# A change to a kernel

A Trainium2 kernel in raw Bass. Each change is traced through the code before it is run; then its result is given, and at the end why.

## The inputs

From the reference program:

~~~python
kernel_name = 'mk_macaron_d1_jaxref_r4_0318c1'
_drawn_inputs = setup_inputs
def setup_inputs(seed: int=0):
    np.random.seed(seed)
    _w = jnp.asarray
    def _L0_attn_setup():
        import jax, jax.numpy as jnp
        import numpy as np
        NUM_HEADS = 16
        ROPE_BASE = 10000.0
        QK_GAIN_INIT = 12.0
        EPS = 1e-06
        ROPE_MASK = jnp.asarray(np.tile([1.0, 0.0], NUM_HEADS // 2), dtype=jnp.float32)
        def _rope_cos_sin(seqlen, head_dim, dtype):
            half = head_dim // 2
            inv_freq = ROPE_BASE ** (-jnp.arange(0, half, dtype=jnp.float32) / half)
            theta = jnp.arange(seqlen, dtype=jnp.float32)[:, None] * inv_freq[None, :]
            return (jnp.cos(theta).astype(dtype), jnp.sin(theta).astype(dtype))
        def _apply_rope(t, cos, sin):
            d2 = t.shape[-1] // 2
            t1, t2 = (t[..., :d2], t[..., d2:])
            c = cos[None, :, None, :]
            s = sin[None, :, None, :]
            return jnp.concatenate([t1 * c - t2 * s, t1 * s + t2 * c], axis=-1)
        def _unit_norm(t):
            return t * jax.lax.rsqrt(jnp.sum(t * t, axis=-1, keepdims=True) + EPS)
        key = jax.random.key(seed)
        k0, k1, k2 = jax.random.split(key, 3)
        B, S, Dm = (2, 512, 512)
        x = jax.random.normal(k0, (B, S, Dm), dtype=jnp.float32)
        w_qkv = jax.random.normal(k1, (Dm, 3 * Dm), dtype=jnp.float32) * Dm ** (-0.5)
        w_out = jax.random.normal(k2, (Dm, Dm), dtype=jnp.float32) * Dm ** (-0.5)
        q_gain = jnp.full((NUM_HEADS,), QK_GAIN_INIT, dtype=jnp.float32)
        return {'x': x, 'w_qkv': w_qkv, 'w_out': w_out, 'q_gain': q_gain}
    _L0_attn_in = _L0_attn_setup()
    def _L0_ffn_setup():
        import jax, jax.numpy as jnp
        import numpy as np
        DIM_IN = 512
        DIM_HIDDEN = 2048
        key = jax.random.key(seed)
        k_x, k_g, k_u, k_d = jax.random.split(key, 4)
        s_in = 1.0 / np.sqrt(DIM_IN)
        s_hid = 1.0 / np.sqrt(DIM_HIDDEN)
        x = jax.random.normal(k_x, (4, 512, DIM_IN), dtype=jnp.float32)
        w_gate = jax.random.uniform(k_g, (DIM_HIDDEN, DIM_IN), jnp.float32, -s_in, s_in)
        w_up = jax.random.uniform(k_u, (DIM_HIDDEN, DIM_IN), jnp.float32, -s_in, s_in)
        w_down = jax.random.uniform(k_d, (DIM_IN, DIM_HIDDEN), jnp.float32, -s_hid, s_hid)
        return {'x': x, 'w_gate': w_gate, 'w_up': w_up, 'w_down': w_down}
    _L0_ffn_in = _L0_ffn_setup()
    _d = {'L0_attn_x': _L0_attn_in['x'], 'L0_attn_w_qkv': _L0_attn_in['w_qkv'], 'L0_attn_w_out': _L0_attn_in['w_out'], 'L0_attn_q_gain': _L0_attn_in['q_gain'], 'L0_ffn_w_gate': _L0_ffn_in['w_gate'], 'L0_ffn_w_up': _L0_ffn_in['w_up'], 'L0_ffn_w_down': _L0_ffn_in['w_down']}
    _x0 = _d['L0_attn_x']
    _d['L0_attn_x'] = jax.random.normal(jax.random.fold_in(jax.random.key(seed), 1), (8, 512, 512), dtype=_x0.dtype)
    del _x0
    return _d
def setup_inputs(seed=0):
    import zlib
    import numpy as np
    out = dict(_drawn_inputs(seed))
    spreads = {'L0_attn_q_gain': (12.0, 0.2)}
    factors = {}
    for name, (base, spread) in spreads.items():
        noise = np.random.default_rng([zlib.crc32(name.encode()), seed]).standard_normal(out[name].shape)
        drawn = base * np.exp(spread * noise) if base else spread * noise
        out[name] = jnp.asarray(drawn.astype(out[name].dtype))
    for name, factor in factors.items():
        out[name] = (out[name] * factor).astype(out[name].dtype)
    return out
~~~

## The kernel

This version passes the check below. Parts that the changes do not touch are left out, as marked.

~~~python
import concourse.bass as bass
from concourse import mybir
from concourse.alu_op_type import AluOpType as ALU
ACT = mybir.ActivationFunctionType
AX_X = mybir.AxisListType.X
RMAX = bass.bass_isa.ReduceOp.max
F32, F16, BF16, I32 = mybir.dt.float32, mybir.dt.float16, mybir.dt.bfloat16, mybir.dt.int32
P = 128
B, S, D, H = 8, 512, 512, 16
HD = D // H
HID = 2048
KC = D // P
TT = S // P
HC = HID // P
HH = H // 2
TH = S // 2
QKV_UNITS = ((1, 2, 2, 3, 2), (1, 2, 2, 3, 3))
GH = 4
# ... lines 19 to 28 left out
def build(nc, x, w_qkv, w_out, q_gain, w_gate, w_up, w_down, rope, out):
    def sb(name, cols, dt):
        return nc.alloc_sbuf_tensor(name, [P, cols], dt)
    WG = sb("WG", 2 * KC * HID, F16)[:, :].rearrange("p (s k n) -> p s k n", s=2, k=KC)
    WU = sb("WU", 2 * KC * HID, F16)[:, :].rearrange("p (s k n) -> p s k n", s=2, k=KC)
    WD = sb("WD", 2 * HC * D, F16)[:, :].rearrange("p (s k n) -> p s k n", s=2, k=HC)
    WQ = sb("WQ", 2 * KC * 3 * D, F16)[:, :].rearrange("p (s k n) -> p s k n", s=2, k=KC)
    WO = sb("WO", 2 * KC * D, F16)[:, :].rearrange("p (s k n) -> p s k n", s=2, k=KC)
    at, place = 0, {}
    for name, words in (("xa", TT * D), ("xt", KC * S), ("ffn", 2 * TH + 2 * TH), ("xn", D), ("qt", HH * S // 2),
                        ("kt", HH * S // 2), ("xb", TT * D), ("v", TT * HH * VW // 2), ("work", 3332),
                        ("yt", S * 2), ("xt2", KC * S)):
# ... lines 41 to 43 left out
    def words(name, first=0, n=None):
        a, size = place[name]
        n = size - first if n is None else n
        assert first + n <= size
        return arena[:, a + first:a + first + n]
    def halves(name, first=0, n=None):
# ... lines 50 to 55 stand in the diff
    QT = halves("qt").rearrange("p (h n) -> p h n", h=HH)
    KT = halves("kt").rearrange("p (h n) -> p h n", h=HH)
    V = halves("v").rearrange("p (t h c) -> p t h c", t=TT, h=HH)
    P32 = words("work", 0, SW)
# ... lines 60 to 67 left out
    fH = [words("ffn", TH * i, TH) for i in range(2)]
    HP = [[halves("ffn", 2 * TH + TH * q + TH // 2 * i, TH // 2) for q in range(2)] for i in range(2)]
    RAW = [arena[:, 2048 * (i + 1):2048 * (i + 2)].rearrange("p (i d) -> p i d", i=4) for i in range(4)]
    WD32 = arena[:, 2048:2048 + HC * D]
    assert place["v"][0] >= 2048 + HC * D and at - KC * 3 * D >= place["work"][0]
    RAWQ = arena[:, at - KC * 3 * D:at].rearrange("p (k n) -> p k n", k=KC)
    WDflat, WQflat = WD.rearrange("p s k n -> p (s k n)").bitcast(F32), WQ.rearrange("p s k n -> p (s k n)").bitcast(F32)
    RAWD = [WDflat[:, HID * i:HID * (i + 1)] for i in range(4)]
    RAWO = WQflat[:, 0:KC * D]
# ... lines 77 to 97 left out
    unscale = sb("unscale", 4, F32)
# ... lines 99 to 109 left out
    carrier = sb("carrier", 3 * TT, F32)
    lnbias = sb("lnbias", 1, F32)
    psum = nc.alloc_psum_tensor("psum", [P, 8 * 512], F32)
    def ps(b, a=0, n=512):
        return psum[:, b * 512 + a:b * 512 + a + n]
    def ps16(b):
        return psum[:, b * 512:(b + 1) * 512].bitcast(F16)
    def turn_bank(u, t):
        return 2 if t % 2 and u != 2 else 3
# ... lines 119 to 122 left out
    names = """c_in raw0 raw1 raw2 raw3 down_in qkv_in out_in c_made wscaled wsent w_tr w_hi w_lo
        dn_tr dn_st gmax_in gmax_all scales wd_hi wd_lo sel_done pro_hi pro_lo dve_pro pool_pro
        x_in0 x_in1 stored0 stored1 x1_done x2_done out_ready var_ready rstd_ready xn_done xt_ps xt_hi xt_lo
# ... lines 126 to 129 left out
    s = {n: nc.alloc_semaphore(n) for n in names.split()}
    def per(eng, it, ahead):
        def wait(name, n, k, batch=0):
            eng.wait_ge(s[name], it * n + (ahead + batch) * n + k)
# ... lines 134 to 152 stand in the diff
        gate, up = ([[(name,) + steps[j]] for name in ("gate", "up")] if j < n else ([], []))
        units = [gate, up, down] if down and down[0][2] == HC else [down, gate, up]
        if 1 <= j <= n:
            units[0] = units[0] + [("gated",) + steps[j - 1]]
            units[1] = units[1] + [("parts",) + steps[j - 1]]
        if down and down[0][2] % HC == HC - 1:
            units[2] = units[2] + [("residual", down[0][1], down[0][2] // HC)]
        if j >= n:
            units = [sum(units, [])]
        return [u for u in units if u]
    def order(fill):
# ... lines 164 to 182 stand in the diff
            point()
        late = {0: [("stats", 0, 2)], 1: [("norm", 0, 2), ("turn", 0, 2), ("stats", 0, 3)],
# ... lines 185 to 195 stand in the diff
        pieces = sum(units, [])
        def some(n=1):
            for _ in range(n):
# ... lines 199 to 201 left out
        o += [("stats", 1, 2), ("stats", 1, 3)]
        some(1)
        for hf in range(2):
            turns = []
            for t in range(TT + 1):
                if t < TT:
                    o.append(("qkv", hf, t))
                o += turns
                turns = []
                if t:
                    o.append(("unit", hf, t - 1))
                if hf == 0 and t == 0:
                    o += [("norm", 1, 2), ("turn", 1, 2), ("norm", 1, 3), ("split", 1, 2)]
                if t < TT:
                    o.append(("qkv out", hf, t))
                else:
                    some(2)
                if t == 0:
                    o += [("y turn", 0, 1)] if hf else []
                    some()
                    o += [] if hf else [("turn", 1, 3), ("split", 1, 3)]
                if t:
                    o.append(("stack", hf, t - 1))
# ... lines 225 to 233 stand in the diff
                if h == GH - 1:
                    o.append(("maxima", hf, 0))
                some()
            o.append(("max rows", hf, 0))
            some()
            for h in range(HH):
                o.append(("scores", hf, h))
                if h:
                    o += [("values", hf, h - 1), ("y out", hf, h - 1)]
                o.append(("exp", hf, h))
                some()
                if h == GH + 1:
                    o.append(("y turn", hf, 0))
                if h < GH:
                    some()
                    o += [("scores max", hf, GH + h), ("row max", hf, GH + h)]
                    if h == GH - 1:
                        o.append(("maxima", hf, 1))
# ... lines 252 to 263 left out
        o += [("out part", 0, 1), ("y turn", 1, 1), ("out part", 0, 2), ("out", 0, 0), ("out residual", 0, 0), ("stats", 2, 0),
              ("out", 0, 1), ("out residual", 0, 1), ("norm", 2, 0), ("out", 0, 2), ("stats", 2, 1),
              ("out part", 0, 3), ("turn", 2, 0), ("norm", 2, 1), ("out residual", 0, 2), ("split", 2, 0),
              ("out", 0, 3), ("turn", 2, 1), ("out residual", 0, 3), ("split", 2, 1), ("stats", 2, 2), ("stats", 2, 3)]
        return o
    def run(stages, fill):
        for name, a, b in order(fill):
            if name in stages:
                stages[name](a, b)
    with nc.Block() as block:
        @block.sync
        def _(sp):
            def half_of(batch, th):
                return batch[th * TH:(th + 1) * TH, :].rearrange("(t p) d -> p t d", p=P)
            sp.dma_start(ropev, rope.rearrange("(t p) c -> p t c", p=P)).then_inc(s["c_in"], 16)
            sp.dma_start(gain[:, 0:H], q_gain.rearrange("(a n) -> a n", a=1).broadcast_to([P, H])).then_inc(s["c_in"], 16)
            for j in range(8):
                w = (w_gate if j < 4 else w_up)[(j % 4) * 512:(j % 4 + 1) * 512, :]
                if j >= 4:
                    sp.wait_ge(s["w_tr"], j - 3)
                sp.dma_start(RAW[j % 4], w.rearrange("(i p) d -> p i d", p=P)).then_inc(s[f"raw{j % 4}"], 16)
                if j >= 4:
                    t = j - 4
                    sp.dma_start(RAWD[t], w_down[t * P:(t + 1) * P, :]).then_inc(s["down_in"], 16)
            sp.dma_start(RAWQ, w_qkv.rearrange("(k p) n -> p k n", p=P)).then_inc(s["qkv_in"], 16)
# ... lines 289 to 304 stand in the diff
        def _(pool):
            n = [0]
            def link(ins):
# ... lines 308 to 315 left out
            for m in (ident, ident16, identb):
                link(nc.gpsimd.affine_select(out=m[:, :], in_=m[:, :], compare_op=ALU.not_equal, fill=1.0,
                                             base=0, pattern=[[-1, P]], channel_multiplier=1))
            link(nc.gpsimd.affine_select(out=maskq[:, :], in_=maskq[:, :], compare_op=ALU.is_ge, fill=MASKED,
                                         base=0, pattern=[[-1, P]], channel_multiplier=1))
            nc.gpsimd.affine_select(out=maskk[:, :], in_=maskk[:, :], compare_op=ALU.is_ge, fill=MASKED,
                                    base=0, pattern=[[1, P]], channel_multiplier=-1).then_inc(s["c_made"], 1)
            pool.wait_ge(s["gmax_in"], 1)
            nc.gpsimd.partition_all_reduce(gall[:, 0:1], gmax[:, 0:1], P, RMAX).then_inc(s["gmax_all"], 1)
            def batch(it, ahead, fill):
# ... lines 326 to 332 stand in the diff
                    wait("ssq_ready", 8, i + 1)
                    nc.gpsimd.tensor_tensor(rn[:, c], ss2[:, c], mhalf[:, :], ALU.pow).then_inc(s["r_ready"], 1)
                def rotate(hf, t):
                    i = hf * TT + t
                    wait("qn_done", 8, i + 1)
                    ev = qn[t % 2].rearrange("p (e o c) -> p e o c", o=2, c=HD)[:, :, 0, :]
                    U = ropeU.rearrange("p (e c) -> p e c", c=HD)
                    W = ropeV.rearrange("p (e c) -> p e c", c=HD)
                    hw = HD // 2
                    def table(a, w):
                        return ropev[:, t, a:a + w].unsqueeze(1).broadcast_to([P, HH, w])
                    nc.gpsimd.tensor_tensor(U, ev, table(0, HD), ALU.mult)
                    nc.gpsimd.tensor_tensor(W[:, :, 0:hw], ev[:, :, hw:HD], table(HD, hw), ALU.mult)
                    turns[0] += 1
                    nc.gpsimd.tensor_tensor(W[:, :, hw:HD], ev[:, :, 0:hw], table(HD + hw, hw), ALU.mult).then_inc(s["pool_chain"], 1)
                    wait("pool_chain", 8, turns[0])
                    nc.gpsimd.tensor_tensor(ev, U, W, ALU.add).then_inc(s["rope_done"], 1)
                def scales(*_):
                    pool.wait_ge(s["gmax_in"], 3)
                    nc.gpsimd.partition_all_reduce(gall[:, 1:3], gmax[:, 1:3], P, RMAX).then_inc(s["gmax_all"], 1)
                def pickers(*_):
                    pool.wait_ge(s["wd_lo"], 4)
                    pool.wait_ge(s["gmax_all"], 2)
                    kr = KT[ST:ST + MR, :, :]
                    krv = kr.rearrange("p (a g) n -> p a g n", g=GH)
                    link(nc.gpsimd.memset(kr, 4096.0))
                    link(nc.gpsimd.affine_select(out=krv, in_=krv, compare_op=ALU.is_ge, fill=0.0, base=0,
                                                 pattern=[[0, 2], [-2, GH], [0, S]], channel_multiplier=1))
                    nc.gpsimd.affine_select(out=krv, in_=krv, compare_op=ALU.is_ge, fill=0.0, base=1,
# ... lines 362 to 370 stand in the diff
                act.wait_ge(s["wsent"], j + 1)
                for i in range(4):
                    c, r = 4 * j + i, RAW[j % 4][:, i, :]
                    ins = nc.scalar.activation(r, r, ACT.Copy, scale=wscale[:, c:c + 1])
                ins.then_inc(s["wscaled"], 1)
            scale_rows(0)
            for j in range(8):
# ... lines 378 to 381 left out
                for k in range(KC):
                    nc.scalar.activation(W[:, 0, k, (j % 4) * 512:(j % 4 + 1) * 512], ps((j % 2) * 4 + k), ACT.Copy).then_inc(s["w_hi"], 1)
            act.wait_ge(s["scales"], 1)
            for q in range(4):
                nc.scalar.activation(WD[:, 0, 4 * q:4 * q + 4, :], WD32[:, 2048 * q:2048 * (q + 1)].rearrange("p (k n) -> p k n", n=D),
                                     ACT.Copy, scale=gscale[:, 0:1]).then_inc(s["wd_hi"], 1)
            def batch(it, ahead, fill):
# ... lines 389 to 399 stand in the diff
                    if t >= 2:
                        wait("st_lo", 8, i - 1)
                    nc.scalar.activation(qn[b2], ps(0), ACT.Square, scale=unscale[:, 1:2]).then_inc(s["sq_done"], 1)
                    nc.scalar.activation(qs[b2], ps(0), ACT.Copy, scale=unscale[:, 1:2]).then_inc(s["qs_done"], 1)
                    wait("v_ps", 8, i + 1)
                    nc.scalar.activation(V[:, t, :, HD:2 * HD], ps(1, 0, 256).rearrange("p (h c) -> p h c", c=HD),
                                         ACT.Copy, scale=2.0 ** -17).then_inc(s["vhi_done"], 1)
                def stack(hf, t):
# ... lines 408 to 412 left out
                    nc.scalar.activation(STK[:, :, 0:HD], q3, ACT.Copy)
                    nc.scalar.activation(STK[:, 0:HH, HD:2 * HD], q3[:, 0:HH, :], ACT.Copy)
                    nc.scalar.activation(STK[:, HH:2 * HH, 2 * HD:ST], q3[:, HH:2 * HH, :], ACT.Copy).then_inc(s["st_hi"], 1)
                def stack_out(hf, t):
                    wait("qt_ps", 8, hf * TT + t + 1)
                    nc.scalar.activation(QT[0:ST, :, t * P:(t + 1) * P], ps16(2)[0:ST, :].rearrange("p (h n) -> p h n", h=HH),
                                         ACT.Copy).then_inc(s["qt_ev"], 1)
                def max_rows(hf, g):
                    wait("mt_ps", 4, hf * 2 + g + 1)
                    nc.scalar.activation(QT[ST:ST + MR, g * GH, :], ps16(3)[ST:ST + MR, 0:S], ACT.Copy).then_inc(s["mt_copied"], 1)
                def exp(hf, h):
# ... lines 424 to 431 left out
                    for c in PCOLS:
                        nc.scalar.activation(PHI[:, c], ps(0, 0, SW)[:, c], ACT.Exp, bias=lnbias[:, 0:1],
                                             scale=hscale[:, k:k + 1]).then_inc(s["phi_done"], 1)
                def y_turn(hf, g):
                    k = hf * 2 + g
                    wait("yt_ps", 4, k + 1)
                    nc.scalar.activation(YT[hf][:, 0, g, :], ps(3), ACT.Copy).then_inc(s["yt_hi"], 1)
                def gated(f, i):
                    step("gu_ps", f, i)
                    step("h_lo", f, i, 2)
                    nc.scalar.activation(fH[i % 2], ps(4 + i % 2, 0, TH), ACT.Tanh, scale=tscale[:, i % HC:i % HC + 1]).then_inc(s["tanh_done"], 1)
                def parts(f, i):
                    step("gated", f, i)
                    step("down_done", f, i, 2)
                    nc.scalar.activation(HP[i % 2][0], fH[i % 2], ACT.Copy).then_inc(s["h_hi"], 1)
                def weights(out_, k):
                    if out_:
                        act.wait_ge(s["scales"], 2)
                        nc.scalar.activation(WO[:, 0], RAWO.rearrange("p (k n) -> p k n", k=KC), ACT.Copy, scale=gscale[:, 2:3]).then_inc(s["pro_hi"], 1)
                    else:
                        act.wait_ge(s["pro_lo"], 1)
                        nc.scalar.activation(WQ[:, 0, k], RAWQ[:, k], ACT.Copy, scale=gscale[:, 1:2]).then_inc(s["pro_hi"], 1)
# ... lines 454 to 463 stand in the diff
            n = [0]
            def link(ins):
                n[0] += 1
# ... lines 467 to 473 left out
            g0, g1, g2, g3, g4 = (gain[:, i * H:(i + 1) * H] for i in range(5))
            link(V_.tensor_scalar(g1.bitcast(I32), g0.bitcast(I32), 0x7FFFFFFF, None, ALU.bitwise_and))
            power_of_two(g2, g1)
            link(V_.reciprocal(g3, g2))
            link(V_.tensor_tensor(g4, g0, g3, ALU.mult))
            link(V_.tensor_scalar(hscale[:, :], g2, 2.0 ** -24, None, ALU.mult))
            def w_scales(j):
# ... lines 481 to 485 left out
                V_.tensor_scalar(wscale[:, c], wrec[:, c], 2.0 ** 13, None, ALU.mult).then_inc(s["wsent"], 1)
            w_scales(0)
            w_scales(1)
            for j in range(8):
# ... lines 490 to 492 left out
                for k in range(KC):
                    dve.wait_ge(s["w_hi"], 4 * j + k + 1)
                    c = slice((j % 4) * 512, (j % 4 + 1) * 512)
                    V_.tensor_tensor(W[:, 1, k, c], ps((j % 2) * 4 + k), W[:, 0, k, c], ALU.subtract).then_inc(s["w_lo"], 1)
# ... lines 497 to 499 left out
            for m in range(16):
                q, t = m // 4, m % 4
                dve.wait_ge(s["dn_tr"], m + 1)
                ins = V_.tensor_tensor(WD32v[:, 4 * q:4 * q + 4, t * P:(t + 1) * P], ps(m % 8).rearrange("p (k n) -> p k n", n=P),
                                       pgu[:, 4 * q:4 * q + 4].unsqueeze(2).broadcast_to([P, 4, P]), ALU.mult)
# ... lines 505 to 510 left out
            link(V_.tensor_scalar(unscale[:, 0:1], gpow[:, 0:1], 2.0 ** -14, None, ALU.mult))
            V_.tensor_scalar(gscale[:, 0:1], grec[:, 0:1], 2.0 ** 13, None, ALU.mult).then_inc(s["scales"], 1)
            dve.wait_ge(s["scales"], 1)
            for q in range(4):
                dve.wait_ge(s["wd_hi"], q + 1)
                V_.scalar_tensor_tensor(out=WD[:, 1, 4 * q:4 * q + 4, :].rearrange("p k n -> p (k n)"), in0=WD32[:, 2048 * q:2048 * (q + 1)], scalar=gscale[:, 0:1],
                                        in1=WD[:, 0, 4 * q:4 * q + 4, :].rearrange("p k n -> p (k n)"), op0=ALU.mult, op1=ALU.subtract).then_inc(s["wd_lo"], 1)
            pro_link = link
            LINKS = 3 * TT * 2 + 2 * TT * 2 + 4 + H * 2
# ... lines 520 to 558 stand in the diff
                    V_.scalar_tensor_tensor(out=fH[i % 2], in0=fH[i % 2], scalar=1.0, in1=g, op0=ALU.add, op1=ALU.mult).then_inc(s["a_done"], 1)
                    step("a_done", f, i)
                    V_.scalar_tensor_tensor(out=fH[i % 2], in0=fH[i % 2], scalar=2.0 ** -50, in1=u, op0=ALU.mult, op1=ALU.mult).then_inc(s["gated"], 1)
                def parts(f, i):
                    step("h_hi", f, i)
# ... lines 564 to 572 stand in the diff
                    wait("sq_done", 8, i + 1)
                    link(V_.tensor_reduce(ss[:, c], qn[t % 2].rearrange("p (h c) -> p h c", c=HD), AX_X, ALU.add))
                    V_.tensor_scalar(ss2[:, c], ss[:, c], QK_EPS, 2.0 ** -24, ALU.add, ALU.mult).then_inc(s["ssq_ready"], 1)
                    wait("vhi_done", 8, i + 1)
                    V_.scalar_tensor_tensor(out=V[:, t, :, 0:HD], in0=ps(1, 0, 256).rearrange("p (h c) -> p h c", c=HD), scalar=2.0 ** -17,
                                            in1=V[:, t, :, HD:2 * HD], op0=ALU.mult, op1=ALU.subtract).then_inc(s["vlo_done"], 1)
                def unit(hf, t):
# ... lines 580 to 582 left out
                    link(V_.tensor_tensor(rn[:, 16 * b2:16 * b2 + HH], rn[:, 16 * b2:16 * b2 + HH], gain[:, 4 * H + hf * HH:4 * H + (hf + 1) * HH], ALU.mult))
                    V_.tensor_tensor(qn[b2].rearrange("p (h c) -> p h c", c=HD), qs[b2].rearrange("p (h c) -> p h c", c=HD),
                                     rn[:, 16 * b2:16 * b2 + 16].unsqueeze(2).broadcast_to([P, 2 * HH, HD]), ALU.mult).then_inc(s["qn_done"], 1)
                def stack(hf, t):
                    wait("st_hi", 8, hf * TT + t + 1)
                    q3 = qn[t % 2].rearrange("p (h c) -> p h c", c=HD)
                    V_.tensor_tensor(STK[:, 0:HH, 2 * HD:ST], q3[:, 0:HH, :], STK[:, 0:HH, 0:HD], ALU.subtract)
                    V_.tensor_tensor(STK[:, HH:2 * HH, HD:2 * HD], q3[:, HH:2 * HH, :], STK[:, HH:2 * HH, 0:HD], ALU.subtract).then_inc(s["st_lo"], 1)
# ... lines 591 to 601 left out
                def maxima(hf, g):
# ... lines 603 to 606 left out
                    src = mnegv[:, :, g * GH:(g + 1) * GH]
                    link(V_.tensor_scalar(mstv[:, :, :, 0], src, 2.0 ** -12, None, ALU.mult))
                    V_.scalar_tensor_tensor(out=mstv[:, :, :, 1], in0=src, scalar=2.0 ** -12, in1=mstv[:, :, :, 0], op0=ALU.mult, op1=ALU.subtract).then_inc(s["mst_done"], 1)
# ... lines 610 to 613 left out
                def exp(hf, h):
                    for m, c in enumerate(PCOLS):
                        wait("phi_done", 32, 2 * (hf * HH + h) + m + 1)
                        V_.tensor_tensor(PLO[:, c], P32[:, c], PHI[:, c], ALU.subtract).then_inc(s["plo_done"], 1)
                def y_out(hf, h):
# ... lines 619 to 622 left out
                    yp = ps(3, 0, TT * YW).rearrange("p (t c) -> p t c", t=TT)
# ... lines 624 to 627 left out
                    V_.tensor_tensor(yv, yp[:, :, HD:2 * HD], yv, ALU.add).then_inc(s["y_read"], 1)
                    wait("y_read", 16, hf * HH + h + 1)
                    V_.tensor_tensor(yv, yv, rec.unsqueeze(2).broadcast_to([P, TT, HD]), ALU.mult).then_inc(s["ynorm_done"], 1)
                def y_turn(hf, g):
                    wait("yt_hi", 4, hf * 2 + g + 1)
# ... lines 633 to 641 stand in the diff
                        pro_link(V_.tensor_reduce(gmax[:, 2:3], RAWO, AX_X, ALU.max, apply_absolute_value=True))
                    else:
                        pro_link(V_.tensor_reduce(qmax[:, k:k + 1], RAWQ[:, k], AX_X, ALU.max, apply_absolute_value=True))
                def scales(*_):
# ... lines 646 to 649 left out
                    pro_link(V_.tensor_scalar(unscale[:, 1:2], gpow[:, 1:2], 2.0 ** -22, None, ALU.mult))
                    pro_link(V_.scalar_tensor_tensor(out=unscale[:, 2:3], in0=gpow[:, 1:2], scalar=2.0 ** -18, in1=gpow[:, 2:3], op0=ALU.mult, op1=ALU.mult))
                    V_.tensor_scalar(gscale[:, 1:3], grec[:, 1:3], 2.0 ** 13, None, ALU.mult).then_inc(s["scales"], 1)
                    dve.wait_ge(s["scales"], 2)
                def weights(out_, k):
                    dve.wait_ge(s["pro_hi"], 1 if out_ else k + 2)
                    W, raw, c = ((WO, RAWO, 2) if out_ else (WQ[:, :, k:k + 1], RAWQ[:, k], 1))
                    V_.scalar_tensor_tensor(out=W[:, 1].rearrange("p k n -> p (k n)"), in0=raw, scalar=gscale[:, c:c + 1],
                                            in1=W[:, 0].rearrange("p k n -> p (k n)"), op0=ALU.mult, op1=ALU.subtract).then_inc(s["pro_lo"], 1)
                run({"magnitude": magnitude, "scales": scales, "weights": weights,
# ... lines 660 to 670 stand in the diff
            def three(o, lhs, rhs, first, last):
                T_.matmul(o, lhs(0), rhs(0), start=first, stop=False)
                T_.matmul(o, lhs(0), rhs(1), start=False, stop=False)
                return T_.matmul(o, lhs(1), rhs(0), start=False, stop=last)
            pe.wait_ge(s["c_made"], 1)
            for j in range(8):
# ... lines 677 to 679 left out
                for k in range(KC):
                    for i in range(4):
                        ins = T_.transpose(ps((j % 2) * 4 + k, i * P, P), RAW[j % 4][:, i, k * P:(k + 1) * P], ident[:, :])
# ... lines 683 to 685 left out
            for m in range(16):
# ... lines 687 to 689 left out
                for i in range(4):
                    ins = T_.transpose(ps(m % 8, i * P, P), RAWD[t][:, (4 * q + i) * P:(4 * q + i + 1) * P], ident[:, :])
                ins.then_inc(s["dn_tr"], 1)
            pe.wait_ge(s["wd_lo"], 4)
# ... lines 694 to 710 stand in the diff
                def half_product(f, i, W, at):
# ... lines 712 to 723 stand in the diff
                def down(f, i):
# ... lines 725 to 748 stand in the diff
                        ins = three(ps(0).rearrange("p (a n) -> p a n", a=2), lambda q: XT[0][:, q, kc, t * P:(t + 1) * P],
                                    lambda q: WQ[:, q, kc, 0:2 * D].rearrange("p (a n) -> p a n", a=2)[:, :, hf * 256:(hf + 1) * 256], kc == 0, kc == KC - 1)
                    ins.then_inc(s["qk_ps"], 1)
                    for kc in range(KC):
                        ins = three(ps(1, 0, 256), lambda q: XT[0][:, q, kc, t * P:(t + 1) * P],
                                    lambda q: WQ[:, q, kc, 2 * D + hf * 256:2 * D + (hf + 1) * 256], kc == 0, kc == KC - 1)
                    ins.then_inc(s["v_ps"], 1)
                def stack_turn(hf, t):
                    i = hf * TT + t
                    wait("st_lo", 8, i + 1)
                    if i == 0:
                        wait(*bank2[0])
                    elif t:
# ... lines 762 to 765 left out
                    take(bank3, "kt_ev", 8, i + 1)
# ... lines 767 to 821 left out
                def y_turn(hf, g):
                    k = hf * 2 + g
                    wait("ynorm_done", 16, GH * (k + 1))
                    take(bank3, "yt_lo", 4, k + 1)
                    for t in range(TT):
                        ins = T_.transpose(ps(3, t * P, P), Yf[g][:, t].rearrange("p h c -> p (h c)"), ident[:, :])
                    ins.then_inc(s["yt_ps"], 1)
                def out_chunks(t, chunks):
                    for kc in chunks:
                        ins = three(ps(t % 3), lambda q: YT[kc // 2][:, q, kc % 2, t * P:(t + 1) * P], lambda q: WO[:, q, kc, :], kc == 0, kc == KC - 1)
                    return ins
                def out_part(_, t):
                    if t == 3:
                        wait("x2_done", TT, 1)
                    elif t == 0:
                        wait("yt_lo", 4, 3)
                        wait("phi_done", 32, 32)
                    out_chunks(t, range(KC - 1))
                def out_product(_, t):
                    wait("yt_lo", 4, 4)
                    out_chunks(t, [KC - 1]).then_inc(s["op_ps"], 1)
# ... lines 843 to 852 stand in the diff
    half = HD // 2
    freq = np.float32(10000.0) ** (-np.arange(half, dtype=np.float32) / np.float32(half))
    theta = np.arange(S, dtype=np.float32)[:, None] * freq[None, :]
    c, sn = np.cos(theta), np.sin(theta)
    return np.concatenate([c, c, -sn, sn], axis=1).astype(np.float32)
def kernel(**inputs):
# ... lines 859 to 863 left out
    for name in _INS:
        a = np.ascontiguousarray(inputs[name])
        arrays[f"in_{name}"] = a
        args.append(nc.dram_tensor(f"in_{name}", a.shape, F32, kind="ExternalInput").ap())
    arrays["rope_table"] = rope_table()
    args.append(nc.dram_tensor("rope_table", (S, 64), F32, kind="ExternalInput").ap())
    args.append(nc.dram_tensor("out", (B, S, D), F32, kind="ExternalOutput").ap())
# ... lines 871 to 873 left out
~~~

## The check

Each version is built for the chip and then run in the instruction-level simulator with its race detector on. The run must end, and the outputs must be finite and agree with the reference within bounds. A version can fail by a data race, a semaphore race, a deadlock, NaN or inf, wrong values, a read of memory that it has not written, or a refusal by the build. The simulator fills memory that was never written with NaN and refuses most reads of bytes that still belong to an earlier tile. The race detector takes semaphore waits and drains, with what follows from them, as order. Queue order serves between TensorE's matmuls and transposes, except in the row-tile case below; on another engine it does not order a compute instruction's write after an earlier compute instruction's read, whatever the distance. It also counts as data races, when nothing orders them, two engines on one PSUM bank and 32-partition quadrant, reads included; two matmuls from different row tiles of one tiling mode into one bank and quadrant; and two Pool instructions in which different Q7 cores both read or both write the same 16 partitions, the cores being counted from each operand's start partition. A wait on an engine's compute instruction covers its earlier compute instructions. Most reads of SBUF or PSUM bytes last written under another tensor's name are refused, padding included.

## Change 1, to the kernel above

~~~diff
--- before.py
+++ after.py
@@ -50,6 +50,8 @@
         return words(name, first, n).bitcast(F16)
     xa = words("xa").rearrange("p (t d) -> p t d", t=TT)
     xb = words("xb").rearrange("p (t d) -> p t d", t=TT)
+    def x1_of(fill):
+        return xa if fill == "first" else xb
     xn = [words("xn"), words("qt", 0, D)]
     XT = [halves(n).rearrange("p (s k n) -> p s k n", s=2, k=KC) for n in ("xt", "xt2")]
     YT = [halves(n, 0, 2 * S).rearrange("p (s k n) -> p s k n", s=2, k=2) for n in ("yt", "xt")]
@@ -134,19 +136,30 @@
         return wait
     def per_step(wait, fill):
         place_of = {fi: j for j, fi in enumerate(stream(fill))}
+        late = 0 if fill in ("first", "second") else STEPS
         def step(name, f, i, back=0):
             j = place_of[f, i] - back
-            if fill is not False:
-                wait(name, 2 * STEPS, j + 1 - STEPS)
-            elif j >= 0:
-                wait(name, 2 * STEPS, j + 1)
+            if fill != "first" or j >= 0:
+                wait(name, 2 * STEPS, j + 1 - late)
         return step
+    AHEAD_X = 4
+    def norm_of(fill, u, t):
+        if fill == "first":
+            return {0: t, 1: 4 + t if t < 2 else 8 + t, AHEAD_X: 6 + t, 2: 12 + t}[u]
+        if fill == "second":
+            return {3: t, 1: 4 + t, 2: 8 + t}[u]
+        return {3: t - 4, 0: t, 1: 4 + t, 2: 8 + t}[u]
+    def ffn_norm(f):
+        return {0: 0, 1: 3, 2: AHEAD_X}[f]
     STEPS = 2 * HC
     AHEAD = 2
     def stream(fill):
-        first = [(0, i) for i in range(STEPS)] if fill is not None else []
-        second = [(1, i) for i in range(STEPS)] if fill is not False else []
-        return second[:AHEAD] + first + second[AHEAD:]
+        first, second, ahead = ([(f, i) for i in range(STEPS)] for f in range(3))
+        if fill == "first":
+            return first + ahead
+        if fill == "loop":
+            return second[:AHEAD] + first + second[AHEAD:]
+        return second
     def ffn_units(steps, j):
         n = len(steps)
         down = [("down",) + steps[j - 2]] if j >= 2 else []
@@ -164,19 +177,20 @@
         o = []
         steps = stream(fill)
         units = [ffn_units(steps, j) for j in range(len(steps) + 2)]
-        if fill is None:
+        if fill == "last":
             before = {0: [("norm", 3, 2), ("turn", 3, 2), ("norm", 3, 3), ("split", 3, 2)], 1: [("turn", 3, 3), ("split", 3, 3)]}
             for j, point in enumerate(units):
                 o += sum(point, []) + before.get(j, [])
             return o
         def point():
             o.extend(sum(units.pop(0), []))
-        if fill:
+        if fill != "first":
+            v = 0 if fill == "loop" else 1
             (g0, u0), (a0, g1, u1), (d0, g2, u2) = (units.pop(0) for _ in range(3))
-            o += [("norm", 3, 2), ("stats", 0, 0)] + g0 + [("turn", 3, 2), ("norm", 3, 3), ("stats", 0, 1), ("split", 3, 2)]
-            o += u0 + [("turn", 3, 3), ("norm", 0, 0), ("split", 3, 3)] + a0 + g1
-            o += [("turn", 0, 0), ("norm", 0, 1), ("split", 0, 0)] + u1
-            o += [("turn", 0, 1)] + d0 + [("split", 0, 1)] + g2 + u2
+            o += [("norm", 3, 2), ("stats", v, 0)] + g0 + [("turn", 3, 2), ("norm", 3, 3), ("stats", v, 1), ("split", 3, 2)]
+            o += u0 + [("turn", 3, 3), ("norm", v, 0), ("split", 3, 3)] + a0 + g1
+            o += [("turn", v, 0), ("norm", v, 1), ("split", v, 0)] + u1
+            o += [("turn", v, 1)] + d0 + [("split", v, 1)] + g2 + u2
         else:
             o += [("stats", 0, 0), ("stats", 0, 1), ("norm", 0, 0), ("turn", 0, 0), ("norm", 0, 1), ("split", 0, 0),
                   ("turn", 0, 1), ("split", 0, 1)]
@@ -185,11 +199,14 @@
                 2: [("split", 0, 2), ("norm", 0, 3), ("turn", 0, 3)], 3: [("split", 0, 3)],
                 HC + 2: [("stats", 1, 0)], HC + 3: [("norm", 1, 0), ("turn", 1, 0), ("stats", 1, 1)], HC + 4: [("split", 1, 0)],
                 HC + 5: [("norm", 1, 1), ("turn", 1, 1)], HC + 6: [("split", 1, 1)]}
-        if not fill:
+        if fill == "first":
+            for t in range(TT):
+                for j, name in ((0, "stats"), (1, "norm"), (1, "turn"), (2, "split")):
+                    late.setdefault(HC + 8 + 2 * t + j, []).append((name, AHEAD_X, t))
             late.update({4: [("magnitude", 0, 0)], 5: [("magnitude", 0, 1)], 6: [("magnitude", 0, 2)],
                          7: [("magnitude", 0, 3)], 8: [("magnitude", 1, 0)], 10: [("scales", 0, 0)], 11: [("pickers", 0, 0)], 12: [("weights", 1, 0)],
                          14: [("weights", 0, 0)], 15: [("weights", 0, 1)], 16: [("weights", 0, 2)], 17: [("weights", 0, 3)]})
-        for i in range(STEPS + 2):
+        for i in range(STEPS + 2 if fill != "second" else 0):
             if i:
                 point()
             o += late.get(i, [])
@@ -225,9 +242,8 @@
                 some(QKV_UNITS[hf][t])
                 if t:
                     turns = [("stack turn", hf, t - 1), ("stack out", hf, t - 1)]
-                if fill or t == TT:
-                    o += turns
-                    turns = []
+                o += turns
+                turns = []
             some()
             for h in range(GH):
                 o += [("scores max", hf, h), ("row max", hf, h)]
@@ -289,16 +305,23 @@
             sp.dma_start(RAWO.rearrange("p (k n) -> p k n", k=KC), w_out.rearrange("(k p) n -> p k n", p=P)).then_inc(s["out_in"], 16)
             for th in range(2):
                 sp.dma_start(xa[:, 2 * th:2 * th + 2, :], half_of(x[0], th)).then_inc(s[f"x_in{th}"], 16)
-            with sp.Fori(0, B - 1) as it:
+            sp.wait_ge(s["wd_lo"], 4)
+            sp.wait_ge(s["xn_done"], TT)
+            for th in range(2):
+                sp.dma_start(xb[:, 2 * th:2 * th + 2, :], half_of(x[1], th)).then_inc(s[f"x_in{th}"], 16)
+            for th in range(2):
+                sp.wait_ge(s["out_ready"], 2 * th + 2)
+                sp.dma_start(half_of(out[0], th), xa[:, 2 * th:2 * th + 2, :]).then_inc(s[f"stored{th}"], 16)
+            with sp.Fori(0, B - 2) as it:
                 for th in range(2):
-                    sp.wait_ge(s["x2_done"], it * TT + 2 * th + 2)
-                    sp.dma_start(xa[:, 2 * th:2 * th + 2, :], half_of(x[it + 1], th)).then_inc(s[f"x_in{th}"], 16)
+                    sp.wait_ge(s["x2_done"], it * TT + TT + 2 * th + 2)
+                    sp.dma_start(xb[:, 2 * th:2 * th + 2, :], half_of(x[it + 2], th)).then_inc(s[f"x_in{th}"], 16)
                 for th in range(2):
-                    sp.wait_ge(s["out_ready"], it * TT + 2 * th + 2)
-                    sp.dma_start(half_of(out[it], th), xb[:, 2 * th:2 * th + 2, :]).then_inc(s[f"stored{th}"], 16)
+                    sp.wait_ge(s["out_ready"], it * TT + TT + 2 * th + 2)
+                    sp.dma_start(half_of(out[it + 1], th), xa[:, 2 * th:2 * th + 2, :]).then_inc(s[f"stored{th}"], 16)
             for th in range(2):
                 sp.wait_ge(s["out_ready"], (B - 1) * TT + 2 * th + 2)
-                sp.dma_start(half_of(out[B - 1], th), xb[:, 2 * th:2 * th + 2, :]).then_inc(s[f"stored{th}"], 16)
+                sp.dma_start(half_of(out[B - 1], th), xa[:, 2 * th:2 * th + 2, :]).then_inc(s[f"stored{th}"], 16)
             for th in range(2):
                 sp.wait_ge(s[f"stored{th}"], 16 * B)
         @block.gpsimd
@@ -326,7 +349,7 @@
                 wait = per(pool, it, ahead)
                 turns = [0]
                 def stats(u, t):
-                    wait("var_ready", 12, 4 * u + t + 1)
+                    wait("var_ready", 12, norm_of(fill, u, t) + 1)
                     nc.gpsimd.tensor_tensor(rstd[:, t:t + 1], var2[:, t:t + 1], mhalf[:, 0:1], ALU.pow).then_inc(s["rstd_ready"], 1)
                 def qkv_out(hf, t):
                     i, c = hf * TT + t, slice(16 * (t % 2), 16 * (t % 2) + 16)
@@ -362,9 +385,10 @@
                                             pattern=[[0, 2], [2, GH], [0, S]], channel_multiplier=-1).then_inc(s["sel_done"], 1)
                     pool.wait_ge(s["sel_done"], 1)
                 run({"stats": stats, "qkv out": qkv_out, "unit": rotate, "scales": scales, "pickers": pickers}, fill)
-            batch(0, 0, False)
-            with pool.Fori(0, B - 1) as it:
-                batch(it, 1, True)
+            batch(0, 0, "first")
+            batch(0, 1, "second")
+            with pool.Fori(0, B - 2) as it:
+                batch(it, 2, "loop")
         @block.scalar
         def _(act):
             def scale_rows(j):
@@ -389,11 +413,8 @@
                 wait = per(act, it, ahead)
                 step = per_step(wait, fill)
                 def split(u, t):
-                    if u < 3:
-                        wait("xt_ps", 12, 4 * u + t + 1)
-                    else:
-                        wait("xt_ps", 12, 8 + t + 1, -1)
-                    nc.scalar.activation(XT[u // 2][:, 0, :, t * P:(t + 1) * P], ps(turn_bank(u, t)).rearrange("p (k n) -> p k n", k=KC), ACT.Copy).then_inc(s["xt_hi"], 1)
+                    wait("xt_ps", 12, norm_of(fill, u, t) + 1)
+                    nc.scalar.activation(XT[u > 1][:, 0, :, t * P:(t + 1) * P], ps(turn_bank(u, t)).rearrange("p (k n) -> p k n", k=KC), ACT.Copy).then_inc(s["xt_hi"], 1)
                 def qkv_out(hf, t):
                     i, b2 = hf * TT + t, t % 2
                     wait("qk_ps", 8, i + 1)
@@ -454,10 +475,11 @@
                 run({"split": split, "qkv out": qkv_out, "stack": stack, "stack out": stack_out, "max rows": max_rows,
                      "weights": weights,
                      "exp": exp, "y turn": y_turn, "gated": gated, "parts": parts}, fill)
-            batch(0, 0, False)
-            with act.Fori(0, B - 1) as it:
-                batch(it, 1, True)
-            batch(0, B, None)
+            batch(0, 0, "first")
+            batch(0, 1, "second")
+            with act.Fori(0, B - 2) as it:
+                batch(it, 2, "loop")
+            batch(0, B, "last")
         @block.vector
         def _(dve):
             V_ = nc.vector
@@ -520,39 +542,40 @@
             def batch(it, ahead, fill):
                 wait = per(dve, it, ahead)
                 step = per_step(wait, fill)
-                n = [0]
+                n = [2 * TT if fill == "second" else 0]
                 def link(ins):
                     n[0] += 1
                     ins.then_inc(s["dve_chain"], 1)
                     wait("dve_chain", LINKS, n[0])
+                def normed(u):
+                    return {0: x1_of(fill), 1: x1_of(fill), 2: xa, 3: xa, AHEAD_X: xb}[u]
                 def stats(u, t):
-                    src = (xa, xa, xb)[u]
-                    if u == 0:
+                    src = normed(u)
+                    if u == AHEAD_X:
+                        wait(f"x_in{t // 2}", 16, 32)
+                    elif u == 0:
                         wait(f"x_in{t // 2}", 16, 16)
                     else:
                         wait(f"x{u}_done", TT, t + 1)
                     n[0] += 1
                     V_.bn_stats(stat[:, 6 * t:6 * t + 6], src[:, t, :]).then_inc(s["dve_chain"], 1)
                     wait("dve_chain", LINKS, n[0])
-                    V_.memset(carrier[:, 4 * u + t:4 * u + t + 1], 0.0)
+                    V_.memset(carrier[:, 4 * (u % 3) + t:4 * (u % 3) + t + 1], 0.0)
                     link(V_.bn_aggr(mv[:, 2 * t:2 * t + 2], stat[:, 6 * t:6 * t + 6]))
                     V_.tensor_scalar(var2[:, t:t + 1], mv[:, 2 * t + 1:2 * t + 2], LN_EPS, 2.0 ** -18, ALU.add, ALU.mult).then_inc(s["var_ready"], 1)
                 def norm(u, t):
-                    src = (xa, xa, xb, xb)[u]
-                    k, batch = (4 * u + t, 0) if u < 3 else (8 + t, -1)
-                    wait("rstd_ready", 12, k + 1, batch)
-                    if k >= 2 or fill is not False:
-                        wait("xt_ps", 12, k - 1, batch)
+                    src = normed(u)
+                    k = norm_of(fill, u, t)
+                    wait("rstd_ready", 12, k + 1)
+                    if k >= 2 or fill != "first":
+                        wait("xt_ps", 12, k - 1)
                     if t % 2 and u == 2:
                         wait("s2_ps", 32, 32)
                     V_.tensor_scalar(xn[t % 2], src[:, t, :], mv[:, 2 * t:2 * t + 1], rstd[:, t:t + 1], ALU.subtract, ALU.mult).then_inc(s["xn_done"], 1)
                 def split(u, t):
-                    if u < 3:
-                        wait("xt_hi", 12, 4 * u + t + 1)
-                    else:
-                        wait("xt_hi", 12, 8 + t + 1, -1)
+                    wait("xt_hi", 12, norm_of(fill, u, t) + 1)
                     c = slice(t * P, (t + 1) * P)
-                    V_.tensor_tensor(XT[u // 2][:, 1, :, c], ps(turn_bank(u, t)).rearrange("p (k n) -> p k n", k=KC), XT[u // 2][:, 0, :, c], ALU.subtract).then_inc(s["xt_lo"], 1)
+                    V_.tensor_tensor(XT[u > 1][:, 1, :, c], ps(turn_bank(u, t)).rearrange("p (k n) -> p k n", k=KC), XT[u > 1][:, 0, :, c], ALU.subtract).then_inc(s["xt_lo"], 1)
                 def gated(f, i):
                     g, u = ps(4 + i % 2, 0, TH), ps(4 + i % 2, TH, TH)
                     step("tanh_done", f, i)
@@ -564,9 +587,9 @@
                     V_.tensor_tensor(HP[i % 2][1], fH[i % 2], HP[i % 2][0], ALU.subtract).then_inc(s["h_lo"], 1)
                 def residual(f, th):
                     step("down_done", f, HC * (th + 1) - 1)
-                    dst, name = ((xa, "x1_done"), (xb, "out_ready"))[f]
+                    dst, name = ((x1_of(fill), "x1_done"), (xa, "out_ready"), (xb, "x1_done"))[f]
                     for t in (2 * th, 2 * th + 1):
-                        V_.scalar_tensor_tensor(out=dst[:, t, :], in0=ps(6 * f + t % 2), scalar=unscale[:, 0:1], in1=dst[:, t, :],
+                        V_.scalar_tensor_tensor(out=dst[:, t, :], in0=ps((6 if f else 0) + t % 2), scalar=unscale[:, 0:1], in1=dst[:, t, :],
                                                 op0=ALU.mult, op1=ALU.add).then_inc(s[name], 1)
                 def qkv_out(hf, t):
                     i, c = hf * TT + t, slice(16 * (t % 2), 16 * (t % 2) + 16)
@@ -633,9 +656,9 @@
                     V_.tensor_tensor(YT[hf][:, 1, g, :], ps(3), YT[hf][:, 0, g, :], ALU.subtract).then_inc(s["yt_lo"], 1)
                 def out_residual(_, t):
                     wait("op_ps", TT, t + 1)
-                    if t % 2 == 0 and fill:
+                    if t % 2 == 0 and fill != "first":
                         wait(f"stored{t // 2}", 16, 16, -1)
-                    V_.scalar_tensor_tensor(out=xb[:, t, :], in0=ps(t % 3), scalar=unscale[:, 2:3], in1=xa[:, t, :], op0=ALU.mult, op1=ALU.add).then_inc(s["x2_done"], 1)
+                    V_.scalar_tensor_tensor(out=xa[:, t, :], in0=ps(t % 3), scalar=unscale[:, 2:3], in1=x1_of(fill)[:, t, :], op0=ALU.mult, op1=ALU.add).then_inc(s["x2_done"], 1)
                 def magnitude(out_, k):
                     dve.wait_ge(s["out_in" if out_ else "qkv_in"], 16)
                     if out_:
@@ -660,11 +683,12 @@
                      "stats": stats, "norm": norm, "split": split, "gated": gated, "parts": parts, "residual": residual,
                      "qkv out": qkv_out, "unit": unit, "stack": stack, "stack out": stack_out, "row max": row_max,
                      "maxima": maxima, "max rows": max_rows, "exp": exp, "y out": y_out, "y turn": y_turn, "out residual": out_residual}, fill)
-                assert fill is None or n[0] == LINKS, (n[0], LINKS)
-            batch(0, 0, False)
-            with dve.Fori(0, B - 1) as it:
-                batch(it, 1, True)
-            batch(0, B, None)
+                assert fill == "last" or n[0] == LINKS + 2 * TT * (fill == "first"), (n[0], LINKS)
+            batch(0, 0, "first")
+            batch(0, 1, "second")
+            with dve.Fori(0, B - 2) as it:
+                batch(it, 2, "loop")
+            batch(0, B, "last")
         @block.tensor
         def _(pe):
             T_ = nc.tensor
@@ -694,17 +718,17 @@
             def batch(it, ahead, fill):
                 wait = per(pe, it, ahead)
                 step = per_step(wait, fill)
-                bank3 = [("xt_lo", 12, 10, -1) if fill is not False else None]
-                bank2 = [None]
+                bank3 = [("xt_lo", 12, norm_of(fill, 3, 1) + 1) if fill != "first" else None]
+                bank2 = [("x2_done", TT, 3, -1) if fill == "second" else None]
                 scored = [None]
                 def take(last, *reader):
                     if last[0]:
                         wait(*last[0])
                     last[0] = reader
                 def turn(u, t):
-                    k, batch = (4 * u + t, 0) if u < 3 else (8 + t, -1)
-                    wait("xn_done", 12, k + 1, batch)
-                    take(bank3 if turn_bank(u, t) == 3 else bank2, "xt_lo", 12, k + 1, batch)
+                    k = norm_of(fill, u, t)
+                    wait("xn_done", 12, k + 1)
+                    take(bank3 if turn_bank(u, t) == 3 else bank2, "xt_lo", 12, k + 1)
                     for kc in range(KC):
                         ins = T_.transpose(ps(turn_bank(u, t), kc * P, P), xn[t % 2][:, kc * P:(kc + 1) * P], ident[:, :])
                     ins.then_inc(s["xt_ps"], 1)
@@ -712,12 +736,12 @@
                     th, c = i // HC, i % HC
                     for kc in range(KC):
                         ins = three(ps(4 + i % 2, at, TH), lambda q: W[:, q, kc, c * P:(c + 1) * P],
-                                    lambda q: XT[f][:, q, kc, th * TH:(th + 1) * TH], kc == 0, kc == KC - 1)
+                                    lambda q: XT[f > 0][:, q, kc, th * TH:(th + 1) * TH], kc == 0, kc == KC - 1)
                     return ins
                 def gate(f, i):
                     step("gated", f, i, 2)
                     if i % HC == 0:
-                        wait("xt_lo", 12, 8 * f + 2 * (i // HC + 1), -f)
+                        wait("xt_lo", 12, norm_of(fill, ffn_norm(f), 2 * (i // HC) + 1) + 1)
                     half_product(f, i, WG, 0)
                 def up(f, i):
                     half_product(f, i, WU, TH).then_inc(s["gu_ps"], 1)
@@ -725,24 +749,26 @@
                     th, c = i // HC, i % HC
                     step("h_lo", f, i)
                     if c == 0 and th:
-                        wait(("x1_done", "out_ready")[f], TT, 2, -f)
-                    elif c == 0 and f == 0 and fill:
+                        wait(*(("x1_done", TT, 2), ("out_ready", TT, 2, -1), ("x1_done", TT, TT + 2))[f])
+                    elif c == 0 and f == 0 and fill != "first":
                         wait("x2_done", TT, TT, -1)
                     for t in range(2):
-                        ins = three(ps(6 * f + t), lambda q: HP[i % 2][q][:, t * P:(t + 1) * P], lambda q: WD[:, q, c, :], c == 0, c == HC - 1)
+                        ins = three(ps((6 if f else 0) + t), lambda q: HP[i % 2][q][:, t * P:(t + 1) * P], lambda q: WD[:, q, c, :], c == 0, c == HC - 1)
                     ins.then_inc(s["down_done"], 1)
                 def qkv(hf, t):
                     i = hf * TT + t
                     if hf == 0:
-                        wait("xt_lo", 12, 4 + t + 1)
+                        wait("xt_lo", 12, norm_of(fill, 1, t) + 1)
                     if t:
                         wait("qs_done", 8, i)
                         wait("vlo_done", 8, i)
                     elif hf:
                         wait("phi_done", 32, 2 * HH)
+                    elif fill == "second":
+                        wait("x2_done", TT, TT, -1)
                     else:
                         wait("x1_done", TT, TT)
-                    if fill is False and i == 0:
+                    if fill == "first" and i == 0:
                         wait("pro_lo", 0, 1 + KC)
                         wait("sel_done", 0, 1)
                     for kc in range(KC):
@@ -843,10 +869,11 @@
                 run({"turn": turn, "gate": gate, "up": up, "down": down, "qkv": qkv, "stack turn": stack_turn, "scores max": scores_max,
                      "max rows": max_rows, "scores": scores, "values": values, "y turn": y_turn,
                      "out part": out_part, "out": out_product}, fill)
-            batch(0, 0, False)
-            with pe.Fori(0, B - 1) as it:
-                batch(it, 1, True)
-            batch(0, B, None)
+            batch(0, 0, "first")
+            batch(0, 1, "second")
+            with pe.Fori(0, B - 2) as it:
+                batch(it, 2, "loop")
+            batch(0, B, "last")
 _INS = ["L0_attn_x", "L0_attn_w_qkv", "L0_attn_w_out", "L0_attn_q_gain", "L0_ffn_w_gate", "L0_ffn_w_up", "L0_ffn_w_down"]
 def rope_table():
     import numpy as np
~~~

### Trace

**Step 1, the hunks.**
- `x1_of`: xa in "first", else xb.
- `per_step`, `norm_of`, `ffn_norm`, `stream`: new index arithmetic for the ffn semaphores and the n=12 norm semaphores (var_ready, rstd_ready, xn_done, xt_ps, xt_hi, xt_lo); f=2 is batch 1's first FFN.
- `order`: "second" skips the 34-trip loop; "first" gains late entries for u=4; stack turns are always emitted at once.
- SP: x[1] into xb early; stores come from xa; `Fori(0, B - 2)`.
- Pool, ACT, DVE, PE: `norm_of` indices, `XT[u > 1]`, `XT[f > 0]`, residual destinations, `n` starting at 2*TT, bank2 initial wait, banks 6/7 for f=2, qkv wait by fill, four phases.

**Step 2, FFN step counts.** Stream lengths are 64 ("first"), 32 ("second"), 64 times 6, and 32 ("last"), 512 in all. `wait(name, 2 * STEPS, j + 1 - late)` gives j+1, then 64+j+1, then 128-32+j+1 = 97+j for it=0, then 512-32+j+1 = 481+j. Before the loop 96 increments exist, and before "last" 96+384 = 480. For j=-2 in "second", the wait is 63, the right slot two back. Lengths are even, so i%2 slots (fH, HP, banks 4/5) keep alternating. The counts agree.

**Step 3, norm counts.** "first" emits norms u0 t0-3 (0-3), u1 t0-1 (4,5), u4 (6-9), u1 t2-3 (10,11), u2 t0-1 (12,13). "second": u3 t2,3 are 12+2, 12+3 = 14,15; u1 is 16-19; u2 is 20,21. Loop it=0: u3 is 24-2 = 22,23; u0 24-27; u1 28-31; u2 32,33; it=1 begins at 34. After it=5 the last index is 93, and "last" has 96-2 = 94. Stats follow the same numbering: "first" emits 16 including u2 t2,t3 (14,15), and "second" begins at 16. Every k has the parity of t, so `wait("xt_ps", 12, k - 1)` guards the right xn slot.

**Step 4, are the u=4 late entries in that order?** Keys are 24+2t, 25+2t and 26+2t, the highest 32, below 34. u1 t0,t1 sit at 18-22, and u1 t2,t3 after the loop. `late.update` uses keys 4-17, so nothing is overwritten.

**Step 5, does DVE stall at `stats(1, 2)` in "first"?** It waits x1_done 3, made by residual(0,1), in unit j=33. The 34 trips pop only 33 units, which would leave j=33 behind. The else branch, however, ends with one `point()` (printed after that hunk), so units 0-33 are popped first. The suspicion falls. gate(2,0), j=32, comes after split(4,1) at key 28, and waits xt_lo 6+1+1 = 8.

**Step 6, the x[1] load.** The arena puts xb at words 9728-11776; WD32 and RAW[3] reach 10240. The DMA waits wd_lo 4, whose DVE instructions follow wd_hi waits, so ACT and DVE reads of WD32 are over. Could its increments satisfy `x_in >= 16` meant for x[0]? `sp.wait_ge(s["xn_done"], TT)` shows that all four u0 stats have passed. stats(4,t) waits 32. Later loads wait x2_done 6 and 8 (it=0), after batch 1's out residual has read xb; the loop waits x_in 2*16+16 = 48. At it=5 the load of x[7] waits 26 and 28 of 32.

**Step 7, xa and stores.** x2 goes to xa in every phase; residual(1,·) updates xa in place. out[0] waits out_ready 2,4; out[it+1] waits 4it+4+2th+2; out[7] waits 30,32. out_residual in "second" waits stored 16, and in loop it waits 16(it+2), matching out[0..it+1]. Each next store needs an out_ready that follows the DVE wait, so the stored semaphores are not mixed. The final wait is 128 for 8 stores. SP's order (store 0, then load 2) meets increments that do not need the later item.

**Step 8, x1_done and link counts.** "first" gives 4+4 increments. "second" stats(1,t) waits 4+t+1, and residual(2,·) supplied 5-8. The loop starts at 8. down(2,16) waits 4+2 = 6, which frees banks 6/7 after residual(2,0). dve_chain: "first" has one more stats group, 2*TT = 8 links; "second" has one fewer than a full batch and starts at 8, ending at LINKS. Both asserts hold.

**Step 9, PSUM.** Banks 6/7: f=2's first down follows PE's wd_lo wait, after the prologue reads. f=1's first down in "second" waits h_lo from a DVE instruction after residual(2,1). Banks 0/1: qkv in "second" waits x2_done 4, all out reads done; f=0's down in the loop waits 4+4 = 8. Bank 2: turn(3,3) waits x2_done 3 in "second"; in the loop its xn_done wait covers out_residual 2. Bank 3 starts from xt_lo 12+2 = 14 in "second" and 24-2 = 22 in the loop, the u2 t1 split. stack_turn's `wait(*bank2[0])` finds the reader from turn(1,3), already emitted at t=0.

**Step 10, SBUF reuse.** XT[1] lies inside the RAWQ range at the arena's end. split(4,0), key 26, writes it; weights(0,3) is at 17 on ACT and DVE, and ACT's xt_ps wait leads back through xn_done to a later DVE instruction. XT[0] is rewritten by split(1,0) at 20, after gate/up (0,15). In "second" split(1,0) writes over YT[1], last read by PE out products before turn(1,0). Next, xn[1] shares qt: norm(4,odd) runs before any QT write of attention. rstd, mv and var2 column t: stats(4,t) follows norm of the same t, and bn_aggr follows a dve_chain wait. The carrier index 4*(4%3)+t stays within 12 columns, ordered by the chain waits.

**Step 11, do all FFN pieces get out before the out phase?** "first" leaves units 34-65, 30*3+2 = 92 pieces; "second" leaves 31 units, 29*3+2 = 89; the passing loop leaves 30 units, 28*3+2 = 86. The printed `some()` calls cannot consume even 86, so the rest is consumed in omitted lines, mostly 252 to 263. Those lines, and the body of `some`, are not visible. Old phase False left almost nothing, so `some` must tolerate an empty list, but a full flush is not shown. This stays the open risk, as does any omitted truth test on `fill`, now a non-empty string everywhere.

**Step 12, weighing.** No printed line yields a fault. The riskiest new access is the x[1] DMA into xb, over old WD32 bytes and on a shared semaphore; `sp.wait_ge(s["wd_lo"], 4)` and `sp.wait_ge(s["xn_done"], TT)` close it. If something fails, unemitted pieces would most likely cause a deadlock. The forecast is a pass.

Verdict before the run: it passes the check (chance of passing: 82 in 100).

### Result

The version passed the check. It also gave the right result on a Trainium2 chip.

## Why change 1 passed

A near version failed with a semaphore race:

~~~text
SemaphoreRace: SP (I-75) increments semaphore 126:x_in0 from 16 to 32 and is not ordered after DVE (I-3086)'s wait for it >= 16, which can be met by SP (I-72) (incremented it to 16) and also by this update: on hardware the wait may pass after either.
~~~

From that version to this one:

~~~diff
--- before.py
+++ after.py
@@ -307,4 +307,5 @@
                 sp.dma_start(xa[:, 2 * th:2 * th + 2, :], half_of(x[0], th)).then_inc(s[f"x_in{th}"], 16)
             sp.wait_ge(s["wd_lo"], 4)
+            sp.wait_ge(s["xn_done"], TT)
             for th in range(2):
                 sp.dma_start(xb[:, 2 * th:2 * th + 2, :], half_of(x[1], th)).then_inc(s[f"x_in{th}"], 16)
~~~

The easiest place to break is the early load of `x[1]`. It increments the same `x_in0` and `x_in1` that DVE's first `stats(0, t)` tests with `wait(f"x_in{t // 2}", 16, 16)`.

`sp.wait_ge(s["wd_lo"], 4)` protects the old WD32 bytes under xb. DVE produces that count before it reaches those stats, so it says nothing about their waits. The near version had only this wait. SP (I-75) could raise `x_in0` from 16 to 32 while DVE (I-3086) still tested >= 16, a test that I-72 was meant to meet. The race on `x_in1` is likely but not named.

The added `sp.wait_ge(s["xn_done"], TT)` needs four `norm(0, t)` completions. On DVE the fourth comes after all four `stats(0, t)`, so both tests have passed before SP issues the second pair. Later uses stay apart: `stats(4, t)` tests 32, and the next load waits for x2_done 6 or 8, which DVE reaches only after that test.

The deciding rule, that an increment which could also meet an earlier wait must be ordered after that wait or after the increments that the wait counted, is the race detector's. The Trainium skill's DMA page gives a chip mechanism: with two DMAs in flight on one semaphore, early engine completions of the second can fill the first's count. Harm from the near version on a chip was not run.

The trace in hindsight. The forecast was right. Step 6 decided it: it asked whether x[1]'s increments could meet the wait meant for x[0], and closed that with `sp.wait_ge(s["xn_done"], TT)`. The near version's message confirms that choice.

Step 11 is false where it says the old phase False "left almost nothing": 32 steps give 34 units, and one `point()` plus 33 in the trips pop all 34, leaving none. Its piece counts 92, 89 and 86 recount correctly, and the printed `some()` calls take 64.

Step 11 also rested on left-out lines: the body of `some`, lines 252 to 263, and possible truth tests on `fill`. The pass settles that no fatal stall or wrong value comes from them. Step 6's word addresses assume back-to-back placement, which left-out lines do.

To carry over. When a DMA for the next batch is moved early onto a semaphore that the first batch's load already uses, check that the issuing queue waits for the first load's own increments, or for something the consumer does after its wait on that load. A wait that only frees the destination bytes may come before either.
